# Graph attention over layer-normalised node features with a residual add

A Trainium2 kernel in raw Bass, and a series of changes to it. Each change is traced through the code, then its result is given.

The kernel splits 8192 nodes into 64 row tiles of 128 and each row's adjacency into 8 strips, and drives five engine streams that are ordered only by counted semaphores. A prologue computes the attention scores from `inlayer2`, normalises `x`, and fills `H` with scaled values in fp16 high and low parts. Per row tile the scalar engine turns adjacency into a mask, the vector engine forms weights and transposes them into four `wT` slots (`t_ready`), and the tensor engine multiplies each strip into one of two `acc` banks (`mm_done`). Rows 0 and 1 are interleaved by `strip_order`; later rows go through `row_tiles`, which unrolls some rows and puts the rest in a `Fori` loop. `scale_rows` and `finish` then divide by the row sum, add the residual and the mean for rows without neighbours, and the sync engine stores the tile; row 63 has its own tail on the vector engine.

## The inputs

The reference program's inputs, by name, type and shape:

~~~text
x: float32 [8192, 256]
adj: int32 [8192, 8192]
L0_gnn_inlayer2: float32 [8192, 256]
L0_gnn_W: float32 [128, 256]
L0_gnn_b: float32 [128]
L0_gnn_w1: float32 [128]
L0_gnn_b1: float32 [1]
L0_gnn_w2: float32 [128]
L0_gnn_b2: float32 [1]
~~~

## The kernel

This version passes the check below.

~~~python
from contextlib import ExitStack
import concourse.bass as bass
from concourse import mybir
ALU = mybir.AluOpType
ACT = mybir.ActivationFunctionType
AX = mybir.AxisListType
F32 = mybir.dt.float32
F16 = mybir.dt.float16
BF16 = mybir.dt.bfloat16
I32 = mybir.dt.int32
P = 128
B = 32
Q = P // B
SLOPE = 0.01
EPS = 1e-5
H_SCALE = 2.0 ** 11
W_SCALE = 2.0 ** 15
M_SCALE = 2.0 ** 17
def graph_attention(nc, x, adj, inlayer2, W, b, w1, b1, w2, b2, out):
    N, D = x.shape
    HID = W.shape[0]
    ROWS = N // P
    CHUNK = 4096
    NCH = N // CHUNK
    CQ = CHUNK // Q
    MC = CQ // B
    TS = 8
    NS = ROWS // TS
    SC = MC // TS
    SQ = TS * B
    DV = D + 1
    DVP = D + 32
    HALF = TS // 2
    HR = 4
    RAW = (TS * 2 * DVP - TS * 2 * D) // 2
    FM = D // B
    AS = 2
    assert HID == P and HALF == Q and D == 2 * P and NCH == 2 and SC == Q == 4 and NS == 8
    adj_q = adj.rearrange("(i g r) (c q n) -> i c q r g n", g=Q, r=B, q=Q, n=CQ)
    x_rows = x.rearrange("(i p) d -> i p d", p=P)
    out_rows = out.rearrange("(i p) d -> i p d", p=P)
    x_q = x.rearrange("(c q k t s) d -> c k q s t d", c=NCH, q=Q, k=SC, t=TS)
    in2_q = inlayer2.rearrange("(c q k t s) d -> c k q s t d", c=NCH, q=Q, k=SC, t=TS)
    with ExitStack() as ctx:
        def sb(name, shape, dt):
            return ctx.enter_context(nc.sbuf_tensor(name, shape, dt))
        def sem(name):
            return ctx.enter_context(nc.semaphore(name))
        H = sb("H", [P, ROWS, 2, DVP], F16)
        b_word = sb("b_word", [P, NCH * CQ], F32)
        c_word = sb("c_word", [P, Q * ROWS], F32)
        c_f32 = sb("c_f32", [P, Q * ROWS], F32)
        adj_sb = sb("adj_sb", [P, NCH, Q * CQ], I32)
        mask = sb("mask", [P, NCH, Q * CQ], BF16)
        wgt = sb("wgt", [P, NCH, Q, CQ], F32)
        wT = sb("wT", [P, 4, TS, P], F32)
        x_res = sb("x_res", [P, 2, D], F32)
        o_room = sb("o_room", [P, HALF, D], F32)
        o_raw = o_room[:, 0:2, :]
        o_sb = o_room[:, 2:4, :]
        h_mean = sb("h_mean", [P, D], F32)
        no_nb = sb("no_nb", [P, 2], F32)
        den = sb("den", [P, 2], F32)
        r_den = sb("r_den", [P, 2], F32)
        h_f32 = sb("h_f32", [P, HR - 1, HALF, D], F32)
        ident = sb("ident", [P, P], F32)
        same = sb("same", [P, B], F32)
        w12 = sb("w12", [P, 2], F32)
        b_col = sb("b_col", [P, 1], F32)
        b12 = sb("b12", [1, 2], F32)
        ones = sb("ones", [P, P], F32)
        cst = sb("cst", [P, 2], F32)
        f_col = sb("f_col", [P, ROWS, 2], F32)
        stats = sb("stats", [P, ROWS, 3], F32)
        tiny = sb("tiny", [P, 8], F32)
        f2_rel = sb("f2_rel", [P, ROWS], F32)
        t_row = sb("t_row", [P, ROWS], F32)
        low = sb("low", [P, ROWS], F32)
        var_eps = sb("var_eps", [P, ROWS], F32)
        neg_mul = sb("neg_mul", [P, ROWS], F32)
        D_neg = sb("D_neg", [P, ROWS], F32)
        x_sum = sb("x_sum", [P, AS * TS], F32)
        neg_mean = sb("neg_mean", [P, AS * TS], F32)
        square_sum = sb("square_sum", [P, AS * TS], F32)
        minus_half = sb("minus_half", [P, TS], F32)
        rstd = sb("rstd", [P, ROWS], F32)
        D_big = sb("D_big", [P, ROWS], F32)
        D_inv = sb("D_inv", [P, ROWS], F32)
        D_parts = sb("D_parts", [P, ROWS, 2], F16)
        D_inv_parts = sb("D_inv_parts", [P, ROWS, 2], F16)
        h_mul = sb("h_mul", [P, ROWS], F32)
        h_add = sb("h_add", [P, ROWS], F32)
        h_sum = sb("h_sum", [P, D], F32)
        rp = ctx.enter_context(nc.psum_tensor("rp", [P, 2, CQ], F32))
        acc = ctx.enter_context(nc.psum_tensor("acc", [P, 2, 512], F32))
        acc_room = acc[:, :, :].rearrange("p a n -> p (a n)")
        row0_mask = [[rp[:, 0, :], rp[:, 1, :], acc_room, rp[:, 0, :]], [rp[:, 1, :], rp[:, 0, :], rp[:, 1, :], rp[:, 0, :]]]
        small = ctx.enter_context(nc.psum_tensor("small", [P, 2, 512], F32))
        t_ps = small[:, 0, :]
        hm_ps = small[:, 0, 0:D]
        cst_ps = small[:, 0, 0:2]
        U_ps = small[:, 1, 0:2 * FM]
        fm_ps = small[0:1, 1, 256:256 + P]
        F_ps = small[:, 1, 384:385]
        hs_ps = small[:, 1, 0:D]
        def upper_half(words):
            return words.bitcast(BF16).rearrange("p (n e) -> p n e", e=2)[:, :, 1]
        def lower_half(words):
            return words.bitcast(F16).rearrange("p (n e) -> p n e", e=2)[:, :, 0]
        wT_words = wT[:, :, :, :].rearrange("p a t i -> p (a t i)")
        w_hi = upper_half(wT_words).rearrange("p (a t i) -> p a t i", a=4, t=TS)
        w_lo = lower_half(wT_words).rearrange("p (a t i) -> p a t i", a=4, t=TS)
        mask_room = mask[:, 1, :].bitcast(F32)
        f_rows = mask[:, 0, :].bitcast(F32)
        def matrix_room(i):
            return mask_room[:, D + i * P:D + (i + 1) * P]
        W_sb = mask_room[:, 0:D]
        quads = matrix_room(0)
        f2_of = matrix_room(1)
        b_rep = matrix_room(2)
        pick = mask_room[:, D + 3 * P:D + (3 + Q) * P].rearrange(
            "p (q i) -> p q i", q=Q)
        def in2_stage(k):
            slot = wgt[:, k // 2, :, :].rearrange("p g n -> p (g n)") if k < 4 else \
                adj_sb[:, (k - 4) // 2, :].bitcast(F32)
            return slot[:, (k % 2) * TS * D:(k % 2 + 1) * TS * D].rearrange("p (t d) -> p t d", d=D)
        def x_stage(k):
            strip_room = H[:, TS * k:TS * (k + 1), :, :].rearrange("p t a d -> p (t a d)").bitcast(F32)
            return strip_room[:, RAW:RAW + TS * D].rearrange("p (t d) -> p t d", d=D)
        def h_slot(n):
            return o_room[:, :, :] if n % HR == HR - 1 else h_f32[:, n % HR, :, :]
        W_rep = h_f32[:, 0, :, :].rearrange("p t d -> p (t d)").rearrange(
            "p (m a r) -> p m a r", m=FM, a=Q)
        V = h_f32[:, 1, :, :].rearrange("p t d -> p (t d)").rearrange(
            "p (m i) -> p m i", m=FM)
        in2T = wT[:, :, :, :].rearrange("p (a e) t i -> p a (e t i)", e=2).rearrange(
            "p a (m n) -> p a m n", m=FM)
        f_cols = wgt[:, 1, 0:2, :].rearrange("p g n -> p (g n)")
        b_f32 = wgt[:, 1, 2:4, :].rearrange("p g n -> p (g n)")
        w_loaded = sem("w_loaded")
        biases_loaded = sem("biases_loaded")
        in2_loaded = [sem(f"in2_loaded{i}") for i in range(NS)]
        xs_loaded = [sem(f"xs_loaded{i}") for i in range(NS)]
        zeroed = sem("zeroed")
        hs_zeroed = sem("hs_zeroed")
        ident_ready = sem("ident_ready")
        quads_ready = sem("quads_ready")
        ones_ready = sem("ones_ready")
        b_rep_ready = sem("b_rep_ready")
        pick_ready = sem("pick_ready")
        w_rep_ready = sem("w_rep_ready")
        u_ps_ready = sem("u_ps_ready")
        cst_ps_ready = sem("cst_ps_ready")
        u_ready = sem("u_ready")
        in2T_ready = sem("in2T_ready")
        f_done = sem("f_done")
        f_rows_ready = sem("f_rows_ready")
        f2_of_ready = sem("f2_of_ready")
        dve_step = sem("dve_step")
        f_max_part = sem("f_max_part")
        fm_ps_ready = sem("fm_ps_ready")
        f_max_ready = sem("f_max_ready")
        F_ps_ready = sem("F_ps_ready")
        f2_rel_ready = sem("f2_rel_ready")
        f_offset_ready = sem("f_offset_ready")
        b_ps_ready = sem("b_ps_ready")
        b_ready = sem("b_ready")
        low_ready = sem("low_ready")
        t_ps_ready = sem("t_ps_ready")
        c_exp = sem("c_exp")
        D_exp = sem("D_exp")
        D_scaled = sem("D_scaled")
        h_mul_ready = sem("h_mul_ready")
        neg_mul_ready = sem("neg_mul_ready")
        D_high_ready = sem("D_high_ready")
        D_parts_ready = sem("D_parts_ready")
        stats_ready = sem("stats_ready")
        x_passes = sem("x_passes")
        neg_mean_ready = sem("neg_mean_ready")
        square_var_ready = sem("square_var_ready")
        var_ready = sem("var_ready")
        rstd_ready = sem("rstd_ready")
        h_affine_ready = sem("h_affine_ready")
        h_ready = sem("h_ready")
        hi_ready = sem("hi_ready")
        lo_ready = sem("lo_ready")
        hi_act_ready = sem("hi_act_ready")
        lo_dve_ready = sem("lo_dve_ready")
        D_column_ready = sem("D_column_ready")
        h_sum_done = sem("h_sum_done")
        h_sum_ready = sem("h_sum_ready")
        h_mean_ps_ready = sem("h_mean_ps_ready")
        adj_loaded = [sem(f"adj_loaded{c}") for c in range(NCH)]
        m_ready = sem("m_ready")
        p_ready = sem("p_ready")
        t_ready = sem("t_ready")
        mm_done = sem("mm_done")
        x_loaded = [sem(f"x_loaded{i}") for i in range(2)]
        fin_step = sem("fin_step")
        scaled = sem("scaled")
        pool_step = sem("pool_step")
        h_mean_done = sem("h_mean_done")
        o_ready = sem("o_ready")
        last_sum = sem("last_sum")
        last_ready = sem("last_ready")
        last_stored = sem("last_stored")
        o_stored = [sem(f"o_stored{i}") for i in range(2)]
        def row_tiles(eng, body, ahead=0):
            body(0, 0, 0)
            for v in range(ahead):
                body(2 * v + 1, 1, v)
                body(2 * v + 2, 0, v + 1)
            with eng.Fori(ahead, ROWS // 2 - 1) as v:
                body(2 * v + 1, 1, v)
                body(2 * v + 2, 0, v + 1)
            body(ROWS - 1, 1, ROWS // 2 - 1)
        def is_row(I, n):
            return type(I) is int and I == n
        two_rows = ((0, 0, 0), (0, 1, 0), (0, 2, 0), (0, 3, 0), (0, 0, 1), (0, 1, 1), (1, 0, 0), (1, 1, 0),
                    (1, 2, 0), (1, 3, 0), (0, 2, 1), (0, 3, 1), (1, 0, 1), (1, 1, 1), (1, 2, 1), (1, 3, 1))
        strip_order = ((0, 0), (0, 1), (0, 2), (0, 3), (1, 0), (1, 1), (1, 2), (0, 4),
                       (1, 3), (0, 5), (1, 4), (1, 5), (0, 6), (0, 7), (1, 6), (1, 7))
        def first_two(I):
            return is_row(I, 0) or is_row(I, 1)
        def nth_part(I, g, c):
            return two_rows.index((I, g, c)) + 1 if first_two(I) else 8 * I + (Q * c + g + 1)
        def nth_strip(I, k):
            return strip_order.index((I, k)) + 1 if first_two(I) else 8 * I + (k + 1)
        def wgt_slot(I, c):
            return I if first_two(I) else c
        def wT_slot(I, k):
            return (nth_strip(I, k) - 1) % 4 if first_two(I) else k % 4
        def wait_high(eng, n):
            if n % 4 == 0:
                eng.wait_ge(hi_ready, n // 4 + 1)
            else:
                eng.wait_ge(hi_act_ready, n - n // 4)
        block = ctx.enter_context(nc.Block())
        def load_strip(eng, stage, source, k, signal, quadrants):
            for q in quadrants:
                eng.dma_start(stage[B * q:B * (q + 1), :, :], source[k // SC, k % SC, q]).then_inc(signal, 16)
        def load_adj(eng, I, c, quadrants=(0, 2, 1, 3)):
            for q in quadrants:
                eng.dma_start(adj_sb[B * q:B * (q + 1), c, :].rearrange("r (g n) -> r g n", g=Q),
                              adj_q[I, c, q]).then_inc(adj_loaded[c], 16)
        def load_in2(eng, first, end, quadrants):
            for k in range(first, end):
                load_strip(eng, in2_stage(k), in2_q, k, in2_loaded[k], quadrants)
        def load_x(eng, first, end, quadrants):
            for k in range(first, end):
                load_strip(eng, x_stage(k), x_q, k, xs_loaded[k], quadrants)
        def first_loads(eng, quadrants):
            load_in2(eng, 0, 4, quadrants)
            load_x(eng, 0, 1, quadrants)
            load_in2(eng, 4, 8, quadrants)
        def first_adj(eng, c, quadrants):
            eng.wait_ge(in2T_ready, 2 * (6 + 2 * c))
            load_adj(eng, 0, c, quadrants)
        @block.sync
        def _(sp):
            sp.dma_start(W_sb[:, :], W).then_inc(w_loaded, 16)
            sp.dma_start(w12[:, 0:1], w1.rearrange("(h o) -> h o", o=1)).then_inc(w_loaded, 16)
            sp.dma_start(w12[:, 1:2], w2.rearrange("(h o) -> h o", o=1)).then_inc(w_loaded, 16)
            first_loads(sp, (0, 1))
            load_x(sp, 1, 4, (0, 1))
            first_adj(sp, 0, (0, 1))
            load_x(sp, 4, 8, (0, 1))
            first_adj(sp, 1, (0, 1))
            for i in range(2):
                sp.dma_start(x_res[:, i, :], x_rows[i]).then_inc(x_loaded[i], 16)
            def body(I, par, half):
                for n in range(NS):
                    if n % Q == Q - 1 and not is_row(I, ROWS - 1):
                        sp.wait_ge(m_ready, nth_part(I, Q - 1, n // Q))
                        load_adj(sp, I + 1, n // Q)
                    if n == NS - 1 and not (is_row(I, 0) or is_row(I, 1)):
                        sp.wait_ge(o_ready, I - 1)
                        sp.dma_start(out_rows[I - 2], o_sb[:, par, :]).then_inc(o_stored[par], 16)
                        sp.dma_start(x_res[:, par, :], x_rows[I]).then_inc(x_loaded[par], 16)
            row_tiles(sp, body, ahead=1)
            sp.wait_ge(o_ready, ROWS - 1)
            sp.dma_start(out_rows[ROWS - 2], o_sb[:, 0, :]).then_inc(o_stored[0], 16)
            sp.wait_ge(last_ready, 1)
            sp.dma_start(out_rows[ROWS - 1][0:P // 2], o_sb[0:P // 2, 1, :]).then_inc(o_stored[1], 16)
            for i in range(2):
                sp.wait_ge(o_stored[i], 16 * ROWS // 2)
            sp.wait_ge(last_stored, 16)
        @block.gpsimd
        def _(pool):
            nc.gpsimd.memset(ident[:, :], 0.0).then_inc(zeroed, 1)
            nc.gpsimd.memset(minus_half[:, :], -0.5).then_inc(zeroed, 1)
            pool.wait_ge(zeroed, 2)
            nc.gpsimd.affine_select(out=ident[:, :], in_=ident[:, :], compare_op=ALU.not_equal, fill=1.0, base=0,
                                    pattern=[[-1, P]], channel_multiplier=1).then_inc(ident_ready, 1)
            rstd_order = (0, 2, 1, 3, 4, 5, 6, 7)
            def rstds(k):
                at = slice(TS * k, TS * (k + 1))
                if k < AS:
                    pool.wait_ge(x_passes, 2 * TS * (k + 1))
                    nc.gpsimd.tensor_scalar(var_eps[:, at], square_sum[:, at], 1.0 / D, EPS, ALU.mult,
                                            ALU.add).then_inc(square_var_ready, 1)
                    pool.wait_ge(square_var_ready, k + 1)
                else:
                    pool.wait_ge(var_ready, k - AS + 1)
                nc.gpsimd.tensor_tensor(rstd[:, at], var_eps[:, at], minus_half[:, :], ALU.pow).then_inc(rstd_ready, 1)
            def scale_D():
                pool.wait_ge(D_exp, 1)
                nc.gpsimd.tensor_scalar(D_neg[:, :], D_big[:, :], -H_SCALE, None, ALU.mult).then_inc(D_scaled, 1)
                pool.wait_ge(D_scaled, 1)
                nc.gpsimd.tensor_scalar(D_big[:, :], D_big[:, :], H_SCALE, None, ALU.mult).then_inc(D_scaled, 1)
                pool.wait_ge(D_scaled, 2)
            def affine(k):
                at = slice(TS * k, TS * (k + 1))
                pool.wait_ge(rstd_ready, rstd_order.index(k) + 1)
                nc.gpsimd.tensor_tensor(h_mul[:, at], rstd[:, at], D_big[:, at], ALU.mult).then_inc(h_mul_ready, 1)
                if k < AS:
                    pool.wait_ge(neg_mean_ready, k + 1)
                    pool.wait_ge(h_mul_ready, k + 1)
                    nc.gpsimd.tensor_tensor(h_add[:, at], neg_mean[:, at], h_mul[:, at],
                                            ALU.mult).then_inc(h_affine_ready, 1)
                else:
                    nc.gpsimd.tensor_tensor(neg_mul[:, at], rstd[:, at], D_neg[:, at], ALU.mult).then_inc(neg_mul_ready, 1)
                    pool.wait_ge(neg_mul_ready, k - AS + 1)
                    pool.wait_ge(h_mul_ready, k + 1)
                    nc.gpsimd.tensor_tensor(h_add[:, at], stats[:, at, 1], neg_mul[:, at],
                                            ALU.mult).then_inc(h_affine_ready, 1)
            def parts_of_D():
                pool.wait_ge(D_exp, 2)
                nc.gpsimd.tensor_copy(D_parts[:, :, 0], D_big[:, :]).then_inc(D_high_ready, 1)
                nc.gpsimd.tensor_copy(D_inv_parts[:, :, 0], D_inv[:, :]).then_inc(D_high_ready, 1)
                pool.wait_ge(D_high_ready, 1)
                nc.gpsimd.tensor_tensor(D_parts[:, :, 1], D_big[:, :], D_parts[:, :, 0],
                                        ALU.subtract).then_inc(D_parts_ready, 1)
                pool.wait_ge(D_high_ready, 2)
                nc.gpsimd.tensor_tensor(D_inv_parts[:, :, 1], D_inv[:, :], D_inv_parts[:, :, 0],
                                        ALU.subtract).then_inc(D_parts_ready, 1)
            def D_column(k):
                pool.wait_ge(h_ready, TS * (k + 1))
                pool.wait_ge(D_parts_ready, 1)
                nc.gpsimd.tensor_copy(H[:, TS * k:TS * (k + 1), :, D],
                                      D_parts[:, TS * k:TS * (k + 1), :]).then_inc(D_column_ready, 1)
            def low_of_values(n):
                pool.wait_ge(h_ready, HALF * (n + 1))
                wait_high(pool, n)
                nc.gpsimd.tensor_tensor(H[:, HALF * n:HALF * (n + 1), 1, 0:D], h_slot(n),
                                        H[:, HALF * n:HALF * (n + 1), 0, 0:D], ALU.subtract).then_inc(lo_ready, 1)
            def finish(I, par, half):
                if is_row(I, ROWS - 1):
                    return
                pool.wait_ge(o_stored[par], 16 * half)
                pool.wait_ge(scaled, I + 1)
                pool.wait_ge(x_loaded[par], 16 * half + 16)
                nc.gpsimd.tensor_tensor(x_res[:, par, :], o_raw[:, par, :], x_res[:, par, :],
                                        ALU.add).then_inc(pool_step, 1)
                nc.gpsimd.tensor_scalar(o_sb[:, par, :], h_mean[:, :], no_nb[:, par:par + 1], None,
                                        ALU.mult).then_inc(pool_step, 1)
                pool.wait_ge(pool_step, 2 * I + 2)
                nc.gpsimd.tensor_tensor(o_sb[:, par, :], o_sb[:, par, :], x_res[:, par, :],
                                        ALU.add).then_inc(o_ready, 1)
            rstds(0)
            rstds(2)
            rstds(1)
            scale_D()
            affine(0)
            affine(1)
            parts_of_D()
            low_of_values(0)
            D_column(0)
            rstds(3)
            affine(2)
            rstds(4)
            D_column(1)
            affine(3)
            low_of_values(2)
            affine(4)
            rstds(5)
            D_column(2)
            low_of_values(4)
            affine(5)
            low_of_values(6)
            D_column(3)
            rstds(6)
            rstds(7)
            D_column(4)
            low_of_values(8)
            affine(6)
            D_column(5)
            low_of_values(10)
            affine(7)
            D_column(6)
            low_of_values(12)
            D_column(7)
            low_of_values(14)
            pool.wait_ge(h_mean_done, 1)
            row_tiles(pool, finish, ahead=1)
        @block.scalar
        def _(act):
            act.dma_start(b_col[:, :], b.rearrange("(h o) -> h o", o=1)).then_inc(biases_loaded, 16)
            act.dma_start(b12[:, 0:1], b1.rearrange("(h o) -> h o", o=1)).then_inc(biases_loaded, 16)
            act.dma_start(b12[:, 1:2], b2.rearrange("(h o) -> h o", o=1)).then_inc(biases_loaded, 16)
            first_loads(act, (2, 3))
            def f_to_sbuf(c):
                act.wait_ge(f_done, SC * (c + 1))
                nc.scalar.copy(f_rows[:, c * CQ:(c + 1) * CQ], rp[:, c, :]).then_inc(f_rows_ready, 1)
            def b_of_chunk(c):
                act.wait_ge(b_ps_ready, 2 - c)
                nc.scalar.activation(b_f32[:, c * CQ:(c + 1) * CQ], rp[:, c, :], ACT.Exp, scale=1.0 - SLOPE,
                                     bias=tiny[:, 3:4]).then_inc(b_ready, 1)
            def mask_part(I, g, c):
                n = Q * c + g
                if is_row(I, 0) and n < 2:
                    act.wait_ge(b_ready, 2 - g)
                if is_row(I, 0) and n >= 3:
                    act.wait_ge(p_ready, nth_part(0, *((0, 0), (1, 0), (3, 0), (0, 1), (1, 1))[n - 3]))
                if is_row(I, 1):
                    act.wait_ge(p_ready, 1)
                if is_row(I, 2):
                    act.wait_ge(p_ready, nth_part(1, g, c))
                if not (first_two(I) or is_row(I, 2)):
                    act.wait_ge(p_ready, 8 * I + (n - 7))
                act.wait_ge(adj_loaded[c], 16 * Q * (I + 1))
                place = row0_mask[c][g] if is_row(I, 0) else mask[:, c, g * CQ:(g + 1) * CQ]
                nc.scalar.activation(place, adj_sb[:, c, g * CQ:(g + 1) * CQ], ACT.Relu,
                                     scale=M_SCALE).then_inc(m_ready, 1)
            def scale_rows(I, par, half):
                act.wait_ge(fin_step, 3 * I + 3)
                if not is_row(I, 0):
                    act.wait_ge(o_ready, I - 1)
                nc.scalar.activation(o_raw[:, par, :], acc[:, par, 0:D], ACT.Copy,
                                     scale=r_den[:, par:par + 1]).then_inc(scaled, 1)
            def values(n):
                act.wait_ge(h_affine_ready, n // 2 + 1)
                if n == HR - 1:
                    act.wait_ge(x_passes, 2 * TS * AS)
                if n >= HR:
                    m = n - HR
                    wait_high(act, m)
                    act.wait_ge(lo_dve_ready if m % 2 else lo_ready, m // 2 + 1)
                for t in range(HALF):
                    j = HALF * n + t
                    nc.scalar.activation(h_slot(n)[:, t, :], x_stage(n // 2)[:, j % TS, :], ACT.Relu,
                                         scale=h_mul[:, j:j + 1], bias=h_add[:, j:j + 1]).then_inc(h_ready, 1)
            def high_of_values(n):
                act.wait_ge(h_ready, HALF * (n + 1))
                nc.scalar.copy(H[:, HALF * n:HALF * (n + 1), 0, 0:D], h_slot(n)).then_inc(hi_act_ready, 1)
            def x_pass(n, k, func, accum, **kw):
                if n >= HALF:
                    act.wait_ge(x_passes, n - HALF + 1)
                t = n % TS
                nc.scalar.activation(o_room[:, n % HALF, :], x_stage(k)[:, t, :], func,
                                     accum_out=accum[:, TS * k + t:TS * k + t + 1], **kw).then_inc(x_passes, 1)
            def sums(k):
                act.wait_ge(xs_loaded[k], 64)
                for t in range(TS):
                    x_pass(2 * TS * k + t, k, ACT.Copy, x_sum)
                act.wait_ge(x_passes, 2 * TS * k + TS)
                nc.scalar.mul(neg_mean[:, TS * k:TS * (k + 1)], x_sum[:, TS * k:TS * (k + 1)],
                              -1.0 / D).then_inc(neg_mean_ready, 1)
            def squares(k):
                act.wait_ge(neg_mean_ready, k + 1)
                for t in range(TS):
                    x_pass(2 * TS * k + TS + t, k, ACT.Square, square_sum, bias=neg_mean[:, TS * k + t:TS * k + t + 1])
            sums(0)
            load_x(act, 1, 2, (2, 3))
            squares(0)
            load_x(act, 2, 3, (2, 3))
            load_x(act, 3, 4, (2, 3))
            f_to_sbuf(0)
            first_adj(act, 0, (2, 3))
            load_x(act, 4, 5, (2, 3))
            sums(1)
            f_to_sbuf(1)
            squares(1)
            load_x(act, 5, 6, (2, 3))
            act.wait_ge(f2_rel_ready, 1)
            nc.scalar.activation(D_big[:, :], f2_rel[:, :], ACT.Exp, scale=SLOPE).then_inc(D_exp, 1)
            nc.scalar.activation(D_inv[:, :], f2_rel[:, :], ACT.Exp, scale=-SLOPE).then_inc(D_exp, 1)
            act.wait_ge(f_offset_ready, 1)
            b_of_chunk(1)
            b_of_chunk(0)
            values(0)
            act.wait_ge(t_ps_ready, 1)
            nc.scalar.activation(c_f32[:, :].rearrange("p (c q m) -> p q c m", c=NCH, q=Q),
                                 t_ps[:, 0:Q * ROWS].rearrange("p (q c m) -> p q c m", q=Q, c=NCH),
                                 ACT.Exp).then_inc(c_exp, 1)
            mask_part(0, 0, 0)
            mask_part(0, 1, 0)
            load_x(act, 6, 7, (2, 3))
            mask_part(0, 2, 0)
            values(1)
            mask_part(0, 3, 0)
            values(2)
            values(3)
            load_x(act, 7, 8, (2, 3))
            high_of_values(1)
            high_of_values(2)
            first_adj(act, 1, (2, 3))
            values(4)
            values(5)
            high_of_values(3)
            high_of_values(5)
            values(6)
            mask_part(0, 0, 1)
            mask_part(0, 1, 1)
            high_of_values(6)
            values(7)
            mask_part(1, 0, 0)
            high_of_values(7)
            mask_part(1, 1, 0)
            mask_part(1, 2, 0)
            mask_part(1, 3, 0)
            mask_part(0, 2, 1)
            mask_part(0, 3, 1)
            values(8)
            values(9)
            values(10)
            high_of_values(9)
            values(11)
            high_of_values(10)
            mask_part(1, 0, 1)
            high_of_values(11)
            mask_part(1, 1, 1)
            mask_part(1, 2, 1)
            values(12)
            mask_part(1, 3, 1)
            values(13)
            high_of_values(13)
            values(14)
            values(15)
            high_of_values(14)
            mask_part(2, 0, 0)
            high_of_values(15)
            mask_part(2, 1, 0)
            mask_part(2, 2, 0)
            mask_part(2, 3, 0)
            scale_rows(0, 0, 0)
            def body(I, par, half):
                if first_two(I):
                    return
                for c in range(NCH):
                    for g in range(Q):
                        if not (is_row(I, 2) and c == 0):
                            mask_part(I, g, c)
                if not is_row(I, 2):
                    scale_rows(I - 2, par, half - 1)
            row_tiles(act, body, ahead=1)
            scale_rows(ROWS - 2, 0, ROWS // 2 - 1)
            act.wait_ge(last_ready, 1)
            act.dma_start(out_rows[ROWS - 1][P // 2:P], o_sb[P // 2:P, 1, :]).then_inc(last_stored, 16)
        @block.vector
        def _(dve):
            steps = [0]
            def then_wait(ins):
                steps[0] += 1
                ins.then_inc(dve_step, 1)
                dve.wait_ge(dve_step, steps[0])
            nc.vector.memset(ones[:, :], 1.0).then_inc(ones_ready, 1)
            then_wait(nc.vector.memset(quads[:, :], 0.0))
            for q in range(Q):
                nc.vector.memset(quads[B * q:B * (q + 1), B * q:B * (q + 1)], 1.0).then_inc(quads_ready, 1)
            dve.wait_ge(w_loaded, 3 * 16)
            nc.vector.tensor_copy(W_rep[:, :, :, :], W_sb[:, :].rearrange("p (m r) -> p m r", m=FM).unsqueeze(2)
                                  .broadcast_to([P, FM, Q, B])).then_inc(w_rep_ready, 1)
            dve.wait_ge(ones_ready, 1)
            dve.wait_ge(biases_loaded, 3 * 16)
            nc.vector.tensor_scalar(b_rep[:, :], ones[:, :], b_col[:, 0:1], None, ALU.mult).then_inc(b_rep_ready, 1)
            def turn_in2(k):
                dve.wait_ge(in2_loaded[k], 64)
                if k >= 2:
                    dve.wait_ge(f_done, k - 1)
                for e in range(2):
                    nc.vector.transpose(in2T[:, k % 2, :, :].rearrange("p m (t s) -> p t m s", t=TS)[
                                            :, HALF * e:HALF * (e + 1), :, :],
                                        in2_stage(k)[:, HALF * e:HALF * (e + 1), :]).then_inc(in2T_ready, 1)
            turn_in2(0)
            dve.wait_ge(u_ps_ready, 1)
            for a in range(Q):
                nc.vector.tensor_scalar(V[:, :, B * a:B * (a + 1)].rearrange("p m (o v) -> p m o v", o=2),
                                        U_ps.rearrange("p (m o) -> p m o", m=FM).unsqueeze(3)
                                        .broadcast_to([P, FM, 2, B // 2]),
                                        quads[:, B * a:B * a + 1], None, ALU.mult).then_inc(u_ready, 1)
            dve.wait_ge(u_ready, Q)
            nc.vector.memset(hs_ps, 0.0).then_inc(hs_zeroed, 1)
            dve.wait_ge(cst_ps_ready, 1)
            nc.vector.tensor_copy(cst[:, :], cst_ps).then_inc(u_ready, 1)
            dve.wait_ge(ident_ready, 1)
            turn_in2(1)
            for q in range(Q):
                nc.vector.tensor_copy(pick[:, q, :].rearrange("p (a r) -> p a r", a=Q),
                                      ident[:, B * q:B * (q + 1)].unsqueeze(1).broadcast_to([P, Q, B])
                                      ).then_inc(pick_ready, 1)
            nc.vector.tensor_reduce(same[:, :], ident[:, :].rearrange("p (q s) -> p s q", q=Q), AX.X,
                                    ALU.add).then_inc(pick_ready, 1)
            dve.wait_ge(pick_ready, Q + 1)
            nc.vector.tensor_scalar(f2_of[:, :], quads[:, :], same[:, B // 2:B // 2 + 1], None,
                                    ALU.mult).then_inc(f2_of_ready, 1)
            def chunk_f(c):
                at = slice(c * ROWS // NCH, (c + 1) * ROWS // NCH)
                dve.wait_ge(f_rows_ready, c + 1)
                dve.wait_ge(in2T_ready, 2 * SC)
                then_wait(nc.vector.transpose(f_cols[:, c * CQ:(c + 1) * CQ], f_rows[:, c * CQ:(c + 1) * CQ]))
                then_wait(nc.vector.tensor_copy(f_col[:, at, :], f_cols[:, c * CQ:(c + 1) * CQ].rearrange(
                    "p (j o v) -> p j o v", o=2, v=B // 2)[:, :, :, 0]))
                then_wait(nc.vector.reduce_max(tiny[:, 6 + c:7 + c], f_col[:, at, 1], AX.X))
                if c == 1:
                    nc.vector.tensor_tensor(tiny[:, 0:1], tiny[:, 6:7], tiny[:, 7:8], ALU.max).then_inc(f_max_part, 1)
            pair_stats = stats[:, :, :].rearrange("p (j e) s -> p j (e s)", e=2)
            def raw_stats(first, end):
                for j in range(first, end, 2):
                    if j == first or j % TS == 0:
                        dve.wait_ge(xs_loaded[j // TS], 64)
                    nc.vector.bn_stats(out=pair_stats[:, j // 2, :],
                                       in_=x_stage(j // TS)[:, j % TS:j % TS + 2, :].rearrange("p t d -> p d t")
                                       ).then_inc(stats_ready, 1)
            def variance(k):
                at = slice(TS * k, TS * (k + 1))
                dve.wait_ge(stats_ready, TS // 2 * (k - AS + 1))
                nc.vector.tensor_scalar(var_eps[:, at], stats[:, at, 2], 1.0 / D, EPS, ALU.mult,
                                        ALU.add).then_inc(var_ready, 1)
            for k in range(2, NS):
                turn_in2(k)
            chunk_f(0)
            raw_stats(16, 20)
            raw_stats(20, 24)
            chunk_f(1)
            variance(2)
            dve.wait_ge(u_ready, Q + 1)
            then_wait(nc.vector.tensor_tensor(tiny[:, 4:5], cst[:, 0:1], cst[:, 1:2], ALU.add))
            dve.wait_ge(fm_ps_ready, 1)
            nc.vector.reduce_max(tiny[0:1, 1:2], fm_ps, AX.X).then_inc(f_max_ready, 1)
            raw_stats(24, 28)
            dve.wait_ge(F_ps_ready, 1)
            then_wait(nc.vector.tensor_copy(tiny[:, 2:3], F_ps))
            nc.vector.tensor_scalar(f2_rel[:, :], f_col[:, :, 1], tiny[:, 2:3], None,
                                    ALU.subtract).then_inc(f2_rel_ready, 1)
            nc.vector.tensor_scalar(tiny[:, 3:4], F_ps, SLOPE - 1.0, None, ALU.mult).then_inc(f_offset_ready, 1)
            raw_stats(28, 32)
            then_wait(nc.vector.tensor_tensor(tiny[:, 5:6], tiny[:, 4:5], tiny[:, 2:3], ALU.add))
            then_wait(nc.vector.tensor_scalar(t_row[:, :], f_col[:, :, 0], tiny[:, 5:6], 1.0 - SLOPE, ALU.add, ALU.mult))
            nc.vector.tensor_scalar(low[:, :], t_row[:, :], -1.0, 0.0, ALU.mult, ALU.min).then_inc(low_ready, 1)
            variance(3)
            def high_of_values(n):
                dve.wait_ge(h_ready, HALF * (n + 1))
                nc.vector.tensor_copy(H[:, HALF * n:HALF * (n + 1), 0, 0:D], h_slot(n)).then_inc(hi_ready, 1)
            def low_of_values(n):
                at = slice(HALF * n, HALF * (n + 1))
                dve.wait_ge(h_ready, HALF * (n + 1))
                wait_high(dve, n)
                nc.vector.tensor_tensor(H[:, at, 1, 0:D], h_slot(n), H[:, at, 0, 0:D],
                                        ALU.subtract).then_inc(lo_dve_ready, 1)
            def pack(words, values):
                then_wait(nc.vector.tensor_scalar(upper_half(words), upper_half(values), W_SCALE, None, ALU.mult))
                return nc.vector.scalar_tensor_tensor(out=lower_half(words), in0=values, scalar=W_SCALE,
                                                      in1=upper_half(words), op0=ALU.mult, op1=ALU.subtract)
            def pack_b(c):
                dve.wait_ge(b_ready, 2 - c)
                return pack(b_word[:, c * CQ:(c + 1) * CQ], b_f32[:, c * CQ:(c + 1) * CQ])
            def weights(I, g, c):
                dve.wait_ge(m_ready, nth_part(I, g, c))
                if first_two(I) and c == 1 and g == 0:
                    dve.wait_ge(t_ready, nth_strip(I, 3))
                if is_row(I, 2) and c == 0 and g == 0:
                    dve.wait_ge(t_ready, nth_strip(0, 7))
                shown = row0_mask[c][g] if is_row(I, 0) else mask[:, c, g * CQ:(g + 1) * CQ]
                nc.vector.scalar_tensor_tensor(out=wgt[:, wgt_slot(I, c), g, :], in0=b_word[:, c * CQ:(c + 1) * CQ],
                                               scalar=c_word[:, bass.ds(Q * I + g, 1)],
                                               in1=shown, op0=ALU.max, op1=ALU.min).then_inc(p_ready, 1)
            def turn(I, k):
                c, s = divmod(k, SC)
                dve.wait_ge(p_ready, nth_part(I, Q - 1, c))
                if not (first_two(I) and nth_strip(I, k) <= 4):
                    dve.wait_ge(mm_done, nth_strip(I, k) - 4)
                nc.vector.transpose(wT[:, wT_slot(I, k), :, :].rearrange("p t (g r) -> p g t r", g=Q),
                                    wgt[:, wgt_slot(I, c), :, s * SQ:(s + 1) * SQ]).then_inc(t_ready, 1)
            def finish_0(I, par, half):
                dve.wait_ge(mm_done, nth_strip(I, NS - 1))
                if not is_row(I, 0):
                    dve.wait_ge(o_ready, I - 1)
                nc.vector.tensor_scalar(no_nb[:, par:par + 1], acc[:, par, D:DV], 0.0, None,
                                        ALU.is_equal).then_inc(fin_step, 1)
            def finish_1(I, par, half):
                dve.wait_ge(fin_step, 3 * I + 1)
                nc.vector.tensor_tensor(den[:, par:par + 1], acc[:, par, D:DV], no_nb[:, par:par + 1],
                                        ALU.add).then_inc(fin_step, 1)
            def finish_2(I, par, half):
                dve.wait_ge(fin_step, 3 * I + 2)
                nc.vector.reciprocal(r_den[:, par:par + 1], den[:, par:par + 1]).then_inc(fin_step, 1)
            then_wait(pack_b(1))
            then_wait(pack_b(0))
            high_of_values(0)
            dve.wait_ge(c_exp, 1)
            then_wait(pack(c_word[:, :], c_f32[:, :]))
            raw_stats(32, 36)
            weights(0, 0, 0)
            raw_stats(36, 40)
            raw_stats(40, 44)
            weights(0, 1, 0)
            variance(4)
            raw_stats(44, 48)
            weights(0, 2, 0)
            weights(0, 3, 0)
            low_of_values(1)
            turn(0, 0)
            raw_stats(48, 52)
            turn(0, 1)
            variance(5)
            turn(0, 2)
            raw_stats(52, 56)
            high_of_values(4)
            low_of_values(3)
            low_of_values(5)
            turn(0, 3)
            raw_stats(56, 60)
            weights(0, 0, 1)
            weights(0, 1, 1)
            raw_stats(60, 64)
            weights(1, 0, 0)
            low_of_values(7)
            variance(6)
            weights(1, 1, 0)
            weights(1, 2, 0)
            weights(1, 3, 0)
            turn(1, 0)
            variance(7)
            turn(1, 1)
            turn(1, 2)
            high_of_values(8)
            weights(0, 2, 1)
            weights(0, 3, 1)
            low_of_values(9)
            turn(0, 4)
            turn(1, 3)
            turn(0, 5)
            weights(1, 0, 1)
            low_of_values(11)
            weights(1, 1, 1)
            weights(1, 2, 1)
            weights(1, 3, 1)
            turn(1, 4)
            high_of_values(12)
            turn(1, 5)
            turn(0, 6)
            low_of_values(13)
            turn(0, 7)
            turn(1, 6)
            low_of_values(15)
            weights(2, 0, 0)
            weights(2, 1, 0)
            weights(2, 2, 0)
            weights(2, 3, 0)
            turn(1, 7)
            finish_0(0, 0, 0)
            finish_1(0, 0, 0)
            finish_2(0, 0, 0)
            dve.wait_ge(h_sum_done, 1)
            nc.vector.tensor_scalar(h_sum[:, :], hs_ps, 1.0 / (H_SCALE * N), None, ALU.mult).then_inc(h_sum_ready, 1)
            def body(I, par, half):
                if first_two(I):
                    return
                def finish_previous(step):
                    step(I - 1, 1 - par, half - 1 + par)
                def next_weights(g, c):
                    if c == 0:
                        weights(I, g, 1)
                    elif not is_row(I, ROWS - 1):
                        weights(I + 1, g, 0)
                for u in range(NS):
                    c, g = divmod(u, Q)
                    if g == 0:
                        turn(I, u)
                        dve.wait_ge(t_ready, 8 * I + u)
                        if u == 4:
                            finish_previous(finish_1)
                        next_weights(g, c)
                        if u == 4:
                            finish_previous(finish_2)
                    else:
                        next_weights(g, c)
                        turn(I, u)
                        if u == 3:
                            finish_previous(finish_0)
                    if is_row(I, 2) and u == 2:
                        dve.wait_ge(h_mean_ps_ready, 1)
                        nc.vector.tensor_copy(h_mean[:, :], hm_ps).then_inc(h_mean_done, 1)
            row_tiles(dve, body, ahead=1)
            for step in (finish_0, finish_1, finish_2):
                step(ROWS - 1, 1, ROWS // 2 - 1)
            dve.wait_ge(fin_step, 3 * ROWS)
            dve.wait_ge(x_loaded[1], 16 * ROWS // 2)
            dve.wait_ge(o_stored[1], 16 * (ROWS // 2 - 1))
            dve.wait_ge(h_mean_done, 1)
            nc.vector.scalar_tensor_tensor(out=x_res[:, 1, :], in0=acc[:, 1, 0:D], scalar=r_den[:, 1:2],
                                           in1=x_res[:, 1, :], op0=ALU.mult, op1=ALU.add).then_inc(last_sum, 1)
            dve.wait_ge(last_sum, 1)
            nc.vector.scalar_tensor_tensor(out=o_sb[:, 1, :], in0=h_mean[:, :], scalar=no_nb[:, 1:2],
                                           in1=x_res[:, 1, :], op0=ALU.mult, op1=ALU.add).then_inc(last_ready, 1)
        @block.tensor
        def _(pe):
            pe.wait_ge(w_loaded, 3 * 16)
            pe.wait_ge(w_rep_ready, 1)
            for m in range(FM):
                mm = pe.matmul(U_ps[:, 2 * m:2 * (m + 1)], W_rep[:, m, :, :], w12[:, :],
                               start=True, stop=True)
            mm.then_inc(u_ps_ready, 1)
            pe.wait_ge(b_rep_ready, 1)
            pe.wait_ge(biases_loaded, 3 * 16)
            pe.matmul(cst_ps, b_rep[:, :], w12[:, :], start=True, stop=False)
            pe.matmul(cst_ps, ones[0:1, :], b12[:, :], start=False, stop=True).then_inc(cst_ps_ready, 1)
            def f_of_strip(k):
                pe.wait_ge(in2T_ready, 2 * (k + 1))
                for m in range(FM):
                    mm = pe.matmul(rp[:, k // SC, SQ * (k % SC):SQ * (k % SC + 1)], V[:, m, :], in2T[:, k % 2, m, :],
                                   start=(m == 0), stop=(m == FM - 1))
                mm.then_inc(f_done, 1)
            def b_exponents(c):
                pe.wait_ge(f_rows_ready, c + 1)
                for n in range(2):
                    mm = pe.matmul(rp[:, c, n * 512:(n + 1) * 512], f2_of[:, :],
                                   f_rows[:, c * CQ + n * 512:c * CQ + (n + 1) * 512], start=True, stop=True)
                mm.then_inc(b_ps_ready, 1)
            pe.wait_ge(u_ready, Q)
            for k in range(NS):
                f_of_strip(k)
            pe.wait_ge(f2_of_ready, 1)
            b_exponents(1)
            pe.wait_ge(ident_ready, 1)
            pe.wait_ge(f_max_part, 1)
            pe.wait_ge(u_ready, Q + 1)
            pe.transpose(fm_ps, tiny[:, 0:1], ident[:, :]).then_inc(fm_ps_ready, 1)
            pe.wait_ge(f_max_ready, 1)
            pe.matmul(F_ps, ones[0:1, :], tiny[0:1, 1:2], start=True, stop=True).then_inc(F_ps_ready, 1)
            b_exponents(0)
            pe.wait_ge(low_ready, 1)
            pe.wait_ge(pick_ready, Q + 1)
            for q in range(Q):
                mm = pe.matmul(t_ps[:, ROWS * q:ROWS * (q + 1)], pick[:, q, :], low[:, :], start=True, stop=True)
            mm.then_inc(t_ps_ready, 1)
            def products(I, par, k):
                pe.wait_ge(t_ready, nth_strip(I, k))
                if is_row(I, 0):
                    pe.wait_ge(hi_ready, k // 2 + 1)
                    pe.wait_ge(hi_act_ready, 2 * (k + 1) - (k // 2 + 1))
                    for part in (lo_ready, lo_dve_ready, D_column_ready):
                        pe.wait_ge(part, k + 1)
                slot = wT_slot(I, k)
                for t in range(TS):
                    j = TS * k + t
                    for part in range(2):
                        pe.matmul(acc[:, par, 0:DV], w_hi[:, slot, t, :], H[:, j, part, 0:DV],
                                  start=(j == 0 and part == 0), stop=False)
                    mm = pe.matmul(acc[:, par, 0:DV], w_lo[:, slot, t, :], H[:, j, 0, 0:DV],
                                   start=False, stop=(j == ROWS - 1))
                mm.then_inc(mm_done, 1)
            def sum_of_values(k):
                if k == 0:
                    pe.wait_ge(D_parts_ready, 2)
                    pe.wait_ge(hs_zeroed, 1)
                for part in range(2):
                    for j in range(TS * k, TS * (k + 1)):
                        a = B * (j % Q)
                        mm = pe.matmul(hs_ps[a:a + 2, :], D_inv_parts[:, j, :], H[:, j, part, 0:D],
                                       start=(j < Q and part == 0), stop=(j >= ROWS - Q and part == 1))
                return mm
            for I, k in strip_order:
                products(I, I, k)
                if I == 0:
                    mm = sum_of_values(k)
                    if k == NS - 1:
                        mm.then_inc(h_sum_done, 1)
            pe.wait_ge(h_sum_ready, 1)
            pe.matmul(hm_ps, ones[:, :], h_sum[:, :], start=True, stop=True).then_inc(h_mean_ps_ready, 1)
            pe.wait_ge(scaled, 1)
            def body(I, par, half):
                if first_two(I):
                    return
                for k in range(NS):
                    if k == NS - 1:
                        pe.wait_ge(scaled, I)
                    products(I, par, k)
            row_tiles(pe, body, ahead=1)
_INS = ["x", "adj", "L0_gnn_inlayer2", "L0_gnn_W", "L0_gnn_b", "L0_gnn_w1", "L0_gnn_b1", "L0_gnn_w2", "L0_gnn_b2"]
def kernel(**inputs):
    import numpy as np
    import concourse.bacc as bacc
    from concourse.bass_utils import run_bass_kernel_spmd
    nc = bacc.Bacc("TRN2", target_bir_lowering=False, num_devices=1)
    arrays, args = {}, []
    for name in _INS:
        a = np.ascontiguousarray(inputs[name])
        arrays[f"in_{name}_dram"] = a
        args.append(nc.dram_tensor(f"in_{name}_dram", a.shape, mybir.dt.from_np(a.dtype), kind="ExternalInput").ap())
    out = nc.dram_tensor("out_0_dram", inputs["x"].shape, F32, kind="ExternalOutput").ap()
    graph_attention(nc, *args, out)
    r = run_bass_kernel_spmd(nc, [arrays], core_ids=[0])
    return r.results[0]["out_0_dram"]
~~~

## The check

Each version is built for the chip and then run in the instruction-level simulator with its race detector on. The run must end, and the outputs must be finite and agree with the reference within bounds. A version can fail by a data race (a PSUM bank conflict among them), a semaphore race, a deadlock, NaN or inf, wrong values, a read of memory that it has not written, or a refusal by the build. The simulator fills memory that was never written with NaN and refuses most reads of bytes that still belong to an earlier tile.

## Change 1, to the kernel above

~~~diff
--- before.py
+++ after.py
@@ -459,7 +459,7 @@
             def squares(k):
                 act.wait_ge(neg_mean_ready, k + 1)
                 for t in range(TS):
-                    x_pass(2 * TS * k + TS + t, k, ACT.Square, square_sum, bias=neg_mean[:, TS * k + t:TS * k + t + 1])
+                    x_pass(TS * (AS + k) + t, k, ACT.Square, square_sum, bias=neg_mean[:, TS * k + t:TS * k + t + 1])
             sums(0)
             load_x(act, 1, 2, (2, 3))
             squares(0)
~~~

The change numbers the passes of `squares(k)` from `TS * (AS + k)` instead of `2 * TS * k + TS`, so `x_pass` waits on different counts of `x_passes`. Two things are to be checked: whether each wait on `x_passes` in `x_pass` can be met by passes issued before it, and whether the pass that last wrote `o_room[:, n % HALF, :]` has completed when the next one overwrites it.

With `TS = 8` and `AS = 2`, `squares(0)` now issues passes 16 to 23 and `squares(1)` passes 24 to 31. `x_pass` waits for `n - HALF + 1`, so the first pass of `squares(0)` waits for 13. The only passes ahead of it on the scalar engine are 0 to 7, those of `sums(0)`, which bring `x_passes` to 8. Every increment of `x_passes` comes from `x_pass` on this engine, so the ninth must come from the waiting pass or one behind it. The Trainium skill, on its page "TensorE: Matmul & The Clock Gate", calls the ScalarE queue strict FIFO, so none gets past. The engine waits for itself, 8 against 13.

The slots of `o_room` do not change, since 16 + t and 8 + t agree modulo 4, but no pass of `squares(0)` runs.

The rest stops behind it. GpSimd's `rstds(0)` needs `x_passes` at 16. `f_to_sbuf(0)` follows `squares(0)`, so `f_rows_ready` stays 0: `chunk_f(0)` on the vector engine needs 1 and `b_exponents(1)` on the tensor engine needs 2. The kernel deadlocks.

Verdict: it deadlocks.

Result: the version deadlocked.

~~~text
DeadlockException: Deadlock detected!
simulate(): machine quiescent with 33 timeline(s) still parked — deadlock:
  core 0 I-1014: parked on SemWait { wait: SyncWait { sync_type: semaphore, id: 131, ant_name: Some("f_rows_ready"), wait_mode: sem_ge_imm, wait_value: Some(1), wait_reg: None }, receive_overhead_ns: 11 }
  core 0 I-1693: parked on DeviceAcquire { device: Engine { engine: PE, component: WAIT_STAGE }, role: OTHER, parts: DeviceParts { mask: 65535, mode: 0 } }
  core 0 I-1693: parked on SemWait { wait: SyncWait { sync_type: semaphore, id: 131, ant_name: Some("f_rows_ready"), wait_mode: sem_ge_imm, wait_value: Some(2), wait_reg: None }, receive_overhead_ns: 29 }
  core 0 I-1694: parked on DeviceAcquire { device: Engine { engine: PE, component: WAIT_STAGE }, role: OTHER, parts: DeviceParts { mask: 65535, mode: 0 } }
[cut]
~~~

## Change 2, to the kernel above

~~~diff
--- before.py
+++ after.py
@@ -201,9 +201,6 @@
         pool_step = sem("pool_step")
         h_mean_done = sem("h_mean_done")
         o_ready = sem("o_ready")
-        last_sum = sem("last_sum")
-        last_ready = sem("last_ready")
-        last_stored = sem("last_stored")
         o_stored = [sem(f"o_stored{i}") for i in range(2)]
         def row_tiles(eng, body, ahead=0):
             body(0, 0, 0)
@@ -278,13 +275,11 @@
                         sp.dma_start(out_rows[I - 2], o_sb[:, par, :]).then_inc(o_stored[par], 16)
                         sp.dma_start(x_res[:, par, :], x_rows[I]).then_inc(x_loaded[par], 16)
             row_tiles(sp, body, ahead=1)
-            sp.wait_ge(o_ready, ROWS - 1)
-            sp.dma_start(out_rows[ROWS - 2], o_sb[:, 0, :]).then_inc(o_stored[0], 16)
-            sp.wait_ge(last_ready, 1)
-            sp.dma_start(out_rows[ROWS - 1][0:P // 2], o_sb[0:P // 2, 1, :]).then_inc(o_stored[1], 16)
+            for i in range(2):
+                sp.wait_ge(o_ready, ROWS - 1 + i)
+                sp.dma_start(out_rows[ROWS - 2 + i], o_sb[:, i, :]).then_inc(o_stored[i], 16)
             for i in range(2):
                 sp.wait_ge(o_stored[i], 16 * ROWS // 2)
-            sp.wait_ge(last_stored, 16)
         @block.gpsimd
         def _(pool):
             nc.gpsimd.memset(ident[:, :], 0.0).then_inc(zeroed, 1)
@@ -345,8 +340,6 @@
                 nc.gpsimd.tensor_tensor(H[:, HALF * n:HALF * (n + 1), 1, 0:D], h_slot(n),
                                         H[:, HALF * n:HALF * (n + 1), 0, 0:D], ALU.subtract).then_inc(lo_ready, 1)
             def finish(I, par, half):
-                if is_row(I, ROWS - 1):
-                    return
                 pool.wait_ge(o_stored[par], 16 * half)
                 pool.wait_ge(scaled, I + 1)
                 pool.wait_ge(x_loaded[par], 16 * half + 16)
@@ -544,9 +537,8 @@
                 if not is_row(I, 2):
                     scale_rows(I - 2, par, half - 1)
             row_tiles(act, body, ahead=1)
-            scale_rows(ROWS - 2, 0, ROWS // 2 - 1)
-            act.wait_ge(last_ready, 1)
-            act.dma_start(out_rows[ROWS - 1][P // 2:P], o_sb[P // 2:P, 1, :]).then_inc(last_stored, 16)
+            for i in range(2):
+                scale_rows(ROWS - 2 + i, i, ROWS // 2 - 1)
         @block.vector
         def _(dve):
             steps = [0]
@@ -785,15 +777,6 @@
             row_tiles(dve, body, ahead=1)
             for step in (finish_0, finish_1, finish_2):
                 step(ROWS - 1, 1, ROWS // 2 - 1)
-            dve.wait_ge(fin_step, 3 * ROWS)
-            dve.wait_ge(x_loaded[1], 16 * ROWS // 2)
-            dve.wait_ge(o_stored[1], 16 * (ROWS // 2 - 1))
-            dve.wait_ge(h_mean_done, 1)
-            nc.vector.scalar_tensor_tensor(out=x_res[:, 1, :], in0=acc[:, 1, 0:D], scalar=r_den[:, 1:2],
-                                           in1=x_res[:, 1, :], op0=ALU.mult, op1=ALU.add).then_inc(last_sum, 1)
-            dve.wait_ge(last_sum, 1)
-            nc.vector.scalar_tensor_tensor(out=o_sb[:, 1, :], in0=h_mean[:, :], scalar=no_nb[:, 1:2],
-                                           in1=x_res[:, 1, :], op0=ALU.mult, op1=ALU.add).then_inc(last_ready, 1)
         @block.tensor
         def _(pe):
             pe.wait_ge(w_loaded, 3 * 16)
~~~

The change routes the last row through `scale_rows` and `finish` like the other rows, with one full store from the sync queue, and removes the vector-engine tail and its three semaphores. Two things are to be checked: whether `scaled`, `o_ready` and `o_stored` reach every count awaited for row `ROWS - 1`, and whether `o_raw`, `x_res` and `o_sb` at parity 1 are free when that row writes them.

`scale_rows` is issued for row 0 before the loop, for rows 1 to 61 by the body at I = 3 to 63, and for rows 62 and 63 by the new tail: 64 increments of `scaled`, the `I + 1` that `finish` awaits at I = 63. Its own wait on `fin_step` is 3 * 63 + 3 = 192, three per row over 64 rows. `finish` now runs 64 times, so `o_ready` reaches the awaited 63 and 64. The sync body stores rows 0 to 61, 31 per parity; the tail makes 32, and `o_stored[i]` reaches 512.

At parity 1 the previous user is row 61. `scale_rows` writes `o_raw` for row 63 after `o_ready` reaches 62, when row 61's `finish` is done. The load of `x_rows[63]` into `x_res` waits for the same 62, and `finish` waits for `x_loaded[1]` at 512, all 32 loads. It also waits for `o_stored[1]` at 496, 31 full increments of 16. The Trainium skill's page "DMA: Bandwidth & Descriptors" says the full 16 means all data landed, so `o_sb` is free.

Verdict: it passes the check.

Result: the version passed the check.

## Change 3, to the kernel above

~~~diff
--- before.py
+++ after.py
@@ -296,7 +296,7 @@
             def rstds(k):
                 at = slice(TS * k, TS * (k + 1))
                 if k < AS:
-                    pool.wait_ge(x_passes, 2 * TS * (k + 1))
+                    pool.wait_ge(x_passes, TS * (AS + k + 1))
                     nc.gpsimd.tensor_scalar(var_eps[:, at], square_sum[:, at], 1.0 / D, EPS, ALU.mult,
                                             ALU.add).then_inc(square_var_ready, 1)
                     pool.wait_ge(square_var_ready, k + 1)
~~~

The change makes `rstds(k)`, for `k < AS`, wait for `TS * (AS + k + 1)` on `x_passes` instead of `2 * TS * (k + 1)`. Two things are to be checked: whether the awaited count implies that `squares(k)` has written its columns of `square_sum`, and whether the scalar engine can reach that count without anything GpSimd issues after the wait.

The scalar engine issues `sums(0)` as passes 0 to 7, `squares(0)` as 8 to 15, `sums(1)` as 16 to 23 and `squares(1)` as 24 to 31. The new counts are 8 * 3 = 24 for k = 0 and 8 * 4 = 32 for k = 1. Pass 24 stands behind `act.wait_ge(neg_mean_ready, k + 1)` with k = 1, and the `nc.scalar.mul` that raises it to 2 stands behind `x_passes` at 24. No later pass can therefore fill in for an earlier one: 24 means passes 8 to 15 have written `square_sum[:, 0:8]`, and 32 means every pass is done.

Up to pass 31 the scalar engine waits for `xs_loaded[0]` and `xs_loaded[1]`, fed by DMAs from the sync and scalar queues, for `f_done` up to 8 and for `in2T_ready` at 12. The last two come from `f_of_strip` and `turn_in2`. GpSimd enters that chain only through `ident_ready`, issued before `rstds(0)`. The scalar engine's first need of `rstd` is `h_affine_ready` in `values(0)`, which follows `squares(1)`. Both counts are reached.

Verdict: it passes the check.

Result: the version passed the check.

## Change 4, on top of change 2

~~~diff
--- before.py
+++ after.py
@@ -860,7 +860,7 @@
                     if k == NS - 1:
                         pe.wait_ge(scaled, I)
                     products(I, par, k)
-            row_tiles(pe, body, ahead=1)
+            row_tiles(pe, body)
 _INS = ["x", "adj", "L0_gnn_inlayer2", "L0_gnn_W", "L0_gnn_b", "L0_gnn_w1", "L0_gnn_b1", "L0_gnn_w2", "L0_gnn_b2"]
 def kernel(**inputs):
     import numpy as np
~~~

The change calls `row_tiles` on the tensor engine without `ahead=1`, so its `Fori` loop starts at row 1 rather than row 3. Two things are to be checked: whether the `wT` slot and `t_ready` count that `products` uses in each loop iteration name a strip of that row, and whether `mm_done` advances by exactly one per strip that `turn` produces.

Without `ahead=1` the first loop iteration is row 1, with `I` a loop value, so `is_row` is false. `body` does not return, and `nth_strip` and `wT_slot` take their general forms, `8 * I + (k + 1)` and `k % 4`. For row 1, strip 0 these give count 9 and slot 0. But row 1 was turned under `strip_order`, where `(1, 0)` is strip 5, the ninth strip is `(1, 3)`, and slot 0 last received strip 13, `(0, 6)`. The count 9 is long past, since the tensor engine has already waited for 16.

Meanwhile the vector engine comes to `turn(2, 0)` after `h_sum_ready`. It is strip 17, waits for `mm_done` at 17 - 4 = 13, and overwrites slot 0. The matmul of row 1 has no wait for 17, so its read of `wT` and that write are unordered: a data race.

`mm_done` also breaks, as a second fault: row 1's strips are counted again, eight increments that match no `turn`. The first of them follows the loop's first matmul, so the unordered read of `wT` comes earlier.

Verdict: it fails with a data race.

Result: the version failed with a data race.

~~~text
RaceCondition: Single-core race (core 0)
READ(wT) without proper synchronization with prior op WRITE(wT) which is DVE instruction #140, but this READ is only synchronized with DVE instructions through #139.
Prior Instruction I-1244 : DVE StreamTranspose wait:S[mm_done]>=13 out=[dt.float32@wT_set:[[4096, 128], [32, 4], [128, 8], [1, 32]]] in=[dt.float32@wgt_set:[[8192, 128], [1024, 4], [1, 256]]]  update:S[t_ready]++1
Current Instruction I-2297 :  PE Matmult wait:S[t_ready]>=R[PE_tmp_2294] out=[dt.float32@acc_set+512:[[1024, 128], [1, 257]]] in=[dt.float16@H_set:[[36864, 128], [1, 257]], dt.bfloat16@wT_set+1:[[8192, 128], [2, 128]]] start_tensor_calc=True stop_tensor_calc=False tile_size=(128, 128) tile_position=(0, 0) 
~~~
